# A change to a kernel

A Trainium2 kernel in Tile for eight cores. Each change is traced through the code before it is run; then its result is given, and at the end why.

## The inputs

From the reference program:

~~~python
kernel_name = 'mk_sandwich_d1_jaxref_r4_80e32a'
~~~

The reference program's inputs, by name, type and shape, before any split over the cores:

~~~text
L0_attn_x: bfloat16 [8, 512, 256]
L0_attn_Wq: bfloat16 [256, 256]
L0_attn_bq: bfloat16 [256]
L0_attn_Wk: bfloat16 [256, 256]
L0_attn_bk: bfloat16 [256]
L0_attn_Wv: bfloat16 [256, 256]
L0_attn_bv: bfloat16 [256]
L0_attn_gamma: bfloat16 [1]
L0_ffn_W1: bfloat16 [8, 256, 1024]
L0_ffn_b1: bfloat16 [8, 1024]
L0_ffn_W2: bfloat16 [8, 1024, 256]
L0_ffn_b2: bfloat16 [8, 256]
L0_ffn_gate_W: bfloat16 [256, 8]
L0_ffn_shared_W: bfloat16 [256, 256]
L0_ffn_shared_b: bfloat16 [256]
L0_ffn_gamma: bfloat16 [256]
L0_ffn_beta: bfloat16 [256]
~~~

## The kernel

This version passes the check below. Parts that the changes do not touch are left out, as marked.

~~~python
from contextlib import ExitStack
import concourse.bass as bass
import concourse.tile as tile
from concourse import mybir
from concourse.libnrt import PhysicalAddress, get_dma_mask_from_physical, logical_to_physical_core_id
ACT = mybir.ActivationFunctionType
OP = mybir.AluOpType
AX = mybir.AxisListType
F32 = mybir.dt.float32
BF = mybir.dt.bfloat16
U32 = mybir.dt.uint32
I32 = mybir.dt.int32
F16 = mybir.dt.float16
POOL = mybir.EngineType.Pool
T, D, E, H = 4, 256, 8, 1024
NC = 8
NS = 1024
def input_shard_spec():
    return {"L0_attn_x": (("core_a", "core_b", "hbm"), None, None)}
def kernel(tc: tile.TileContext, ins: dict, outs: list) -> None:
    nc = tc.nc
    out = outs[0]
# ... lines 23 to 31 left out
    ):
        front = ExitStack()
        F = front.enter_context(tc.sbuf_pool(name="front", bufs=1))
        fpsum = ExitStack()
        pools = {1: fpsum.enter_context(tc.psum_pool(name="ps", bufs=7))}
        PW = fpsum.enter_context(tc.psum_pool(name="pw", bufs=1))
        def psum(shape, dt=F32, name="ps"):
            return pools[1].tile(shape, dt, name=name, tag=name)
        def psum2(shape, dt=F32, name="p2"):
            return pools[2].tile(shape, dt, name=name, tag=name)
        def warm(n, prev=None):
            for _ in range(n):
                i = nc.tensor.matmul(wps[:], ones[:], wide[:], start=True, stop=True)
                if prev is not None:
                    after(i, prev)
                prev = i
            return i
        def after(i, j):
            tc.add_manual_dep(i.ins, j.ins.name, mybir.DependencyInfo(mybir.DependencyClass.NoSync, mybir.DependencyReason.DATA),
                              reason="order on one engine")
            return i
        x = P.tile([128, T, D], BF, name="x")
        xr = x_in[0].rearrange("(t p) d -> p t d", p=128)
        wqk = F.tile([128, 4, D], BF, name="wqk")
        wv = F.tile([128, 2, D], BF, name="wv")
        wrow = F.tile([128, 2 * D], BF, name="wrow")
        nc.vector.memset(wrow[:], 0.0)
        gw = P.tile([128, 2, E], BF, name="gw")
        gam = P.tile([128, 1], BF, name="gam")
        vr = P.tile([128, 128], BF, name="vr")
        sw = P.tile([128, 2, D], BF, name="sw")
        b2 = P.tile([128, D], BF, name="b2")
        sb = P.tile([128, D], BF, name="sb")
        fgam = P.tile([128, D], BF, name="fgam")
        fbet = P.tile([128, D], BF, name="fbet")
# ... lines 67 to 75 left out
        w1 = [P.tile([128, 2, H], BF, name=f"w1_{e}") for e in range(E)]
        w2 = [P.tile([128, 8, D], BF, name=f"w2_{e}") for e in range(E)]
        nc.scalar.preload_act_table(ACT.Sqrt)
        ones = P.tile([128, 128], BF, name="ones")
        nc.vector.memset(ones[:], 1.0)
        wide = F.tile([128, 512], BF, name="wide")
        nc.vector.memset(wide[:], 0.0)
        wz = wide[:, 0:128]
        wps = PW.tile([128, 512], F32, name="wps")
        warm(5)
        idb = P.tile([128, 128], BF, name="idb")
# ... lines 87 to 89 left out
        xa = F.tile([128, T, D + 1], BF, name="xa")
        nc.gpsimd.memset(xa[:, :, D:D + 1], 1.0)
        eps5 = P.tile([128, 1], F32, name="eps5")
        nc.vector.memset(eps5[:], 1e-5)
        eps6 = P.tile([128, 1], BF, name="eps6")
        nc.vector.memset(eps6[:], 1e-6)
        srow = F.tile([128, D + 1], BF, name="srow")
        arow = F.tile([128, 2 * D], BF, name="arow")
        drow = F.tile([128, 2 * D], BF, name="drow")
        for row in (srow, arow, drow, b2, sb):
            nc.vector.memset(row[:], 0.0)
        idh = P.tile([128, 128], BF, name="idh")
# ... lines 102 to 112 left out
        tri = P.tile([128, 128], BF, name="tri")
        nc.gpsimd.affine_select(out=tri[:], in_=ones[:], compare_op=OP.is_gt, fill=0.0, base=0,
                                pattern=[[1, 128]], channel_multiplier=-1)
        ioS = P.tile([128, 512], F16, name="ioS")
        nc.gpsimd.iota(ioS[:], pattern=[[1, 512]], base=0, channel_multiplier=0, allow_small_or_imprecise_dtypes=True)
        M = P.tile([128, T, 2, 2], BF, name="M")
        nc.gpsimd.iota(M[:, :, :, 0], pattern=[[0, T * 2]], base=0, channel_multiplier=1, allow_small_or_imprecise_dtypes=True)
        combT = P.tile([128, 512], BF, name="combT")
        nc.gpsimd.memset(combT[:], 0.0)
        X3 = F.tile([128, 512], BF, name="X3")
        U3 = F.tile([128, D], BF, name="U3")
        ugh = F.tile([128, 2, 3, E], BF, name="ugh")
# ... lines 125 to 127 left out
        xs = P.tile([128, T, 2, 512], BF, name="xs")
        nc.gpsimd.memset(xs[:, :, :, 256:512], 0.0)
        ye = [P.tile([128, 2, 512], BF, name=f"ye{i}") for i in range(2)]
        for i in range(2):
            nc.gpsimd.memset(ye[i][:], 0.0)
        io8 = P.tile([128, T, 2, E], F32, name="io8")
        nc.gpsimd.iota(io8[:], pattern=[[0, T], [0, 2], [1, E]], base=0, channel_multiplier=0,
                       allow_small_or_imprecise_dtypes=True)
        manual = ExitStack()
        manual.enter_context(tc.manual_schedule(engines={mybir.EngineType.PE, mybir.EngineType.DVE, mybir.EngineType.Activation}))
        mv = P.tile([128, T, 2], F32, name="mv")
        sts = P.tile([128, T, 6], F32, name="sts")
        for t in range(T + 1):
            if t < T:
                nc.vector.bn_stats(sts[:, t, :], x[:, t, :])
            if t > 0:
                nc.vector.bn_aggr(mv[:, t - 1, :], sts[:, t - 1, :])
        xT = F.tile([128, 2, 512], BF, name="xT")
        W = F.tile([128, 2, 2 * D], BF, name="W")
# ... lines 147 to 152 left out
        for c in range(2):
            tp = psum([128, 512], BF)
            for b in range(4):
                nc.tensor.transpose(tp[:, b * 128:(b + 1) * 128], wqk[:, b, c * 128:(c + 1) * 128], idb[:])
            tps.append(tp)
        nc.scalar.copy(xT[:, 0, :], tps[0][:])
        sd = P.tile([128, T], F32, name="sd")
        nc.scalar.activation(sd[:], mv[:, :, 1], ACT.Sqrt, bias=eps5[:, 0:1])
        for c in range(2):
            nc.scalar.copy(W[:, c, :], tps[2 + c][:])
        warm(2)
        r1 = P.tile([128, T], F32, name="r1")
        nc.vector.reciprocal(r1[:], sd[:])
        for t in range(T):
            nc.vector.tensor_scalar(xa[:, t, 0:D], x[:, t, :], mv[:, t, 0:1], r1[:, t:t + 1], OP.subtract, OP.mult)
        S = F.tile([128, 2, D + 1], BF, name="S")
        sps = [psum([128 if m < 2 else 1, D + 1]) for m in range(3)]
        for t in range(T):
            for m in range(3):
# ... lines 172 to 175 left out
        rm = P.tile([128, 2], F32, name="rm")
# ... lines 177 to 180 left out
        gamf = P.tile([128, 1], F32, name="gamf")
        nc.vector.tensor_copy(gamf[:], gam[:])
        rmh = P.tile([128, 2, 2], BF, name="rmh")
        nc.vector.tensor_copy(rmh[:, 0, :], rm[:])
        nc.vector.tensor_sub(rmh[:, 1, :], rm[:], rmh[:, 0, :])
        wvg = F.tile([128, 2, D + 1], BF, name="wvg")
# ... lines 187 to 201 left out
        cols = P.tile([128, 82], F32, name="cols")
        nc.vector.tensor_copy(cols[:], tp[:, 0:82])
        nc.vector.tensor_scalar_mul(wvg[:, :, D], cols[:, 80:82], gamf[:, 0:1])
        bvb = P.tile([128, 2], BF, name="bvb")
        nc.vector.tensor_copy(bvb[:], cols[:, 80:82])
        A = F.tile([128, 2, 2 * D], BF, name="A")
        Dm = F.tile([128, 2, 2 * D], BF, name="Dm")
        aps = [psum([128, 512]), psum([128, 512]), psum([1, 512])]
        for k in range(2):
            nc.tensor.matmul(aps[2][:], S[:, k, D:D + 1], W[:, k, :], start=k == 0, stop=False)
        nc.tensor.matmul(aps[2][:], srow[:, D:D + 1], wrow[:], start=False, stop=True)
        nc.scalar.copy(arow[0:1, :], aps[2][:])
        ws = P.tile([128, 3], F32, name="ws")
        rh = P.tile([128, 2, 18], BF, name="rh")
        gwc = P.tile([128, 2, 9], F32, name="gwc")
        gm = P.tile([128, E], F32, name="gm")
# ... lines 218 to 223 left out
        for m in range(2):
            for k in range(2):
                nc.tensor.matmul(aps[m][:], S[:, k, m * 128:(m + 1) * 128], W[:, k, :], start=k == 0, stop=False)
            nc.tensor.matmul(aps[m][:], srow[:, m * 128:(m + 1) * 128], wrow[:], start=False, stop=True)
            nc.scalar.copy(A[:, m, :], aps[m][:])
            nc.vector.tensor_mul(Dm[:, m, :], aps[m][:], W[:, m, :])
            if m == 0:
                nc.gpsimd.tensor_mul(drow[0:1, :], arow[0:1, :], wrow[0:1, :])
        warm(1)
        gps = []
        for b in range(2):
            gp = psum([128, D])
            for k in range(2):
                nc.tensor.matmul(gp[:], W[:, k, D + b * 128:D + (b + 1) * 128], A[:, k, 0:D], start=k == 0, stop=False)
            nc.tensor.matmul(gp[:], wrow[:, D + b * 128:D + (b + 1) * 128], arow[:, 0:D], start=False, stop=True)
            gps.append(gp)
        nq = psum([128, 4])
        for c in (2, 3, 0, 1):
            for k in range(2):
                nc.tensor.matmul(nq[:, c:c + 1], Dm[:, k, c * 128:(c + 1) * 128], ones[:, 0:1], start=k == 0, stop=False)
            nc.tensor.matmul(nq[:, c:c + 1], drow[:, c * 128:(c + 1) * 128], ones[:, 0:1], start=False, stop=True)
        s4 = P.tile([128, 4], F32, name="s4")
        nc.scalar.activation(s4[:], nq[:], ACT.Sqrt)
        ik = P.tile([128, 2], F32, name="ik")
        nc.vector.reciprocal(ik[:], s4[:, 2:4])
        Gs = F.tile([128, 2, D], BF, name="Gs")
        nc.scalar.activation(Gs[:, 0, :], gps[0][:], ACT.Identity, scale=ik[:, 0:1])
        nc.vector.tensor_scalar_mul(Gs[:, 1, :], gps[1][:], ik[:, 1:2])
        lp = psum([128, T, 9])
        for t in range(T):
            for c in range(2):
                for q in range(2):
                    nc.tensor.matmul(lp[:, t, :], xT[:, c, t * 128:(t + 1) * 128], rh[:, c, q * 9:q * 9 + 9], start=c == 0 and q == 0, stop=c == 1 and q == 1)
        warm(1)
        ups = []
        for b in range(2):
            up = psum([128, D + 1])
            for j in range(2):
                nc.tensor.matmul(up[:], Gs[:, j, b * 128:(b + 1) * 128], wvg[:, j, :], start=j == 0, stop=j == 1)
            ups.append(up)
        ts = psum([128, 2])
        for b in range(2):
            for j in range(2):
                nc.tensor.matmul(ts[:, b:b + 1], Gs[:, j, b * 128:(b + 1) * 128], ones[:, 0:1], start=j == 0, stop=False)
            nc.tensor.matmul(ts[:, b:b + 1], arow[:, b * 128:(b + 1) * 128], eps6[:], start=False, stop=True)
        bs = psum([128, 1])
        for b in range(2):
            nc.tensor.matmul(bs[:], ones[:], bvb[:, b:b + 1], start=b == 0, stop=b == 1)
        l0 = P.tile([128, T, 9], F32, name="l0")
        nc.vector.tensor_copy(l0[:], lp[:])
        rd = P.tile([128, 2], F32, name="rd")
        nc.vector.scalar_tensor_tensor(rd[:], s4[:, 0:2], float(D), ts[:], OP.mult, OP.add)
        C3 = P.tile([128, T, 2], F32, name="C3")
        nc.vector.tensor_copy(C3[:, :, 0], sd[:])
        nc.vector.reciprocal(rd[:], rd[:])
        UT = F.tile([128, 2, D], BF, name="UT")
        nc.scalar.activation(UT[:, 0, :], ups[0][:, 0:D], ACT.Identity, scale=rd[:, 0:1])
        nc.vector.tensor_scalar_mul(UT[:, 1, :], ups[1][:, 0:D], rd[:, 1:2])
        nc.vector.scalar_tensor_tensor(C3[:, :, 1], sd[:], bs[:, 0:1], l0[:, :, E], OP.mult, OP.add)
        T3 = P.tile([128, 2, 2], F32, name="T3")
        for b in range(2):
            nc.vector.tensor_mul(T3[:, b, 0:1], ups[b][:, D:D + 1], rd[:, b:b + 1])
        nc.vector.scalar_tensor_tensor(T3[:, :, 1], s4[:, 0:2], gamf[:, 0:1], rd[:], OP.mult, OP.mult)
        CR = P.tile([128, T, 2, 3], BF, name="CR")
        UR = P.tile([128, 2, 2, 3], BF, name="UR")
        nc.vector.tensor_copy(CR[:, :, :, 0], C3[:])
        nc.vector.tensor_copy(UR[:, :, :, 0], T3[:])
        nc.vector.tensor_copy(CR[:, :, :, 2], C3[:])
        nc.vector.tensor_sub(CR[:, :, :, 1], C3[:], CR[:, :, :, 0])
        nc.vector.tensor_copy(UR[:, :, :, 1], T3[:])
        nc.vector.tensor_sub(UR[:, :, :, 2], T3[:], UR[:, :, :, 0])
        CRf = CR[:].rearrange("p t i j -> p t (i j)")
        URf = UR[:].rearrange("p b i j -> p b (i j)")
        warm(2)
        U = F.tile([128, 2, D], BF, name="U")
        ups = [psum([128, D], BF) for _ in range(2)]
        for b in range(2):
            for m in range(2):
                nc.tensor.transpose(ups[m][:, b * 128:(b + 1) * 128], UT[:, b, m * 128:(m + 1) * 128], idb[:])
        warm(1)
        nc.scalar.copy(U[:, 0, :], ups[0][:])
        nc.vector.tensor_copy(U[:, 1, :], ups[1][:])
        xtp = psum([6, 512], BF)
        for t in range(T):
            nc.tensor.transpose(xtp[:, t * 128:(t + 1) * 128], CRf[:, t, :], idb[:])
        utp = psum([6, D], BF)
        for b in range(2):
            nc.tensor.transpose(utp[:, b * 128:(b + 1) * 128], URf[:, b, :], idb[:])
        nc.scalar.copy(X3[0:6, :], xtp[:])
        nc.vector.tensor_copy(U3[0:6, :], utp[:])
        sde = P.tile([128, T], F32, name="sde")
        nc.vector.tensor_scalar(sde[:], mv[:, :, 1], 1e-5, 1e-5, OP.add, OP.mult)
        x1 = P.tile([128, T, D], F32, name="x1")
        mvz = P.tile([128, T, 2], F32, name="mvz")
        ug = psum([128, 3, E])
        zs = [psum([128, D]) for t in range(T)]
        for t in range(2):
            nc.tensor.matmul(zs[t][:], idb[:], x[:, t, :], start=True, stop=False)
        for m in range(2):
            for b in range(2):
                for q in range(2):
                    nc.tensor.matmul(ug[:, m, :], UT[:, b, m * 128:(m + 1) * 128], rh[:, b, q * 9:q * 9 + E], start=b == 0 and q == 0, stop=b == 1 and q == 1)
        for b in range(2):
            for q in range(2):
                nc.tensor.matmul(ug[0:6, 2, :], URf[:, b, :], rh[:, b, q * 9:q * 9 + E], start=b == 0 and q == 0, stop=b == 1 and q == 1)
        nc.vector.tensor_copy(ugh[:, 0, 0:2, :], ug[:, 0:2, :])
        nc.vector.tensor_copy(ugh[0:6, 0, 2, :], ug[0:6, 2, :])
        nc.vector.tensor_sub(ugh[:, 1, 0:2, :], ug[:, 0:2, :], ugh[:, 0, 0:2, :])
        nc.vector.tensor_sub(ugh[0:6, 1, 2, :], ug[0:6, 2, :], ugh[0:6, 0, 2, :])
        for t in range(T):
            zp = zs[t]
            if t >= 2:
                nc.tensor.matmul(zp[:], idb[:], x[:, t, :], start=True, stop=False)
            for k in range(2):
                nc.tensor.matmul(zp[:], xT[:, k, t * 128:(t + 1) * 128], U[:, k, :], start=False, stop=False)
            nc.tensor.matmul(zp[:], X3[:, t * 128:(t + 1) * 128], U3[:], start=False, stop=True)
            st = R.tile([128, 6], F32, name="st")
            nc.vector.bn_stats(st[:], zp[:])
            nc.vector.bn_aggr(mvz[:, t, :], st[:])
        vz = P.tile([128, T], F32, name="vz")
        nc.vector.tensor_add(vz[:], mvz[:, :, 1], sde[:])
        sdz = P.tile([128, T], F32, name="sdz")
        nc.scalar.activation(sdz[:], vz[:], ACT.Sqrt)
        la = psum([128, T, E])
        for t in range(T):
            for q in range(2):
                for k in range(2):
                    nc.tensor.matmul(la[:, t, :], xT[:, k, t * 128:(t + 1) * 128], ugh[:, q, k, :], start=q == 0 and k == 0, stop=False)
                nc.tensor.matmul(la[:, t, :], X3[:, t * 128:(t + 1) * 128], ugh[:, q, 2, :], start=False, stop=q == 1)
        warm(6)
        rz = P.tile([128, T], F32, name="rz")
        nc.vector.reciprocal(rz[:], sdz[:])
        mx = P.tile([128, T, 8], F32, name="mx")
        ix = P.tile([128, T, 8], U32, name="ix")
        v2 = P.tile([128, T], F32, name="v2")
        xb = P.tile([128, T], F32, name="xb")
        qs = P.tile([128, T], F32, name="qs")
        m2 = P.tile([128, T], F32, name="m2")
        m2q = P.tile([128, T], F32, name="m2q")
        lg = P.tile([128, T, E], F32, name="lg")
        for t in range(T):
            nc.vector.scalar_tensor_tensor(x1[:, t, :], zs[t][:], rz[:, t:t + 1], x[:, t, :], OP.mult, OP.add)
            sq = P.tile([128, D], BF, name=f"sq{t}")
            nc.scalar.activation(sq[:], x1[:, t, :], ACT.Square, accum_out=qs[:, t:t + 1])
            for _ in range(4):
                nc.tensor.matmul(wps[:, 0:D], ones[:], sq[:], start=True, stop=True)
            if t == 0:
                nc.vector.tensor_mul(xb[:], mvz[:, :, 0], rz[:])
                nc.vector.tensor_add(lg[:], la[:], l0[:, :, 0:E])
                nc.vector.tensor_add(m2[:], mv[:, :, 0], xb[:])
                nc.vector.tensor_tensor(lg[:], lg[:], rz[:].unsqueeze(2).broadcast_to([128, T, E]), OP.mult)
                nc.vector.tensor_mul(m2q[:], m2[:], m2[:])
            if t == 1:
                nc.vector.tensor_add(lg[:], lg[:], l0[:, :, 0:E])
            if t == 2:
                for u in range(T):
                    nc.vector.max(mx[:, u, :], lg[:, u, :])
        for t in range(T):
            nc.vector.max_index(ix[:, t, :], mx[:, t, :], lg[:, t, :])
        x1c = P.tile([128, T, D], F32, name="x1c")
        for t in range(T):
            nc.gpsimd.tensor_scalar(x1c[:, t, :], x1[:, t, :], xb[:, t:t + 1], None, OP.subtract)
        nc.vector.scalar_tensor_tensor(v2[:], qs[:], 1.0 / D, m2q[:], OP.mult, OP.subtract)
        sd2 = P.tile([128, T], F32, name="sd2")
        nc.scalar.activation(sd2[:], v2[:], ACT.Sqrt, bias=eps5[:, 0:1])
        ixf = P.tile([128, T, 2], F32, name="ixf")
        nc.vector.tensor_copy(ixf[:], ix[:, :, 0:2])
        r2 = P.tile([128, T], F32, name="r2")
        nc.vector.reciprocal(r2[:], sd2[:])
        nb2 = P.tile([128, T], F32, name="nb2")
        nc.vector.scalar_tensor_tensor(nb2[:], m2[:], -1.0, r2[:], OP.mult, OP.mult)
        x2 = P.tile([128, T, D], BF, name="x2")
        for t in range(2):
            nc.scalar.activation(x2[:, t, :], x1[:, t, :], ACT.Identity, bias=nb2[:, t:t + 1], scale=r2[:, t:t + 1])
        nc.scalar.preload_act_table_set("gelu_and_others")
        oh = P.tile([128, T, 2, E], F32, name="oh")
        nc.vector.tensor_tensor(oh[:], io8[:], ixf[:].unsqueeze(3).broadcast_to([128, T, 2, E]), OP.is_equal)
        mask = P.tile([128, T, E], BF, name="mask")
        nc.vector.tensor_add(mask[:], oh[:, :, 0, :], oh[:, :, 1, :])
        pp = psum([128, T, E])
        nc.tensor.matmul(pp[:], tri[:], mask[:], start=True, stop=False)
        ltk = P.tile([128, T, 2, E], BF, name="ltk")
        nc.vector.tensor_tensor(ltk[:], io8[:], ixf[:].unsqueeze(3).broadcast_to([128, T, 2, E]), OP.is_gt)
        lt = P.tile([128, T, E], BF, name="lt")
        dl = P.tile([128, T], F32, name="dl")
        nc.vector.tensor_sub(dl[:], mx[:, :, 0], mx[:, :, 1])
        nc.vector.tensor_add(lt[:], ltk[:, :, 0, :], ltk[:, :, 1, :])
        nc.vector.tensor_mul(dl[:], dl[:], r2[:])
        nc.tensor.matmul(pp[:], ones[:], lt[:], start=False, stop=True)
        for t in (2, 3):
            nc.vector.tensor_scalar(x2[:, t, :], x1[:, t, :], m2[:, t:t + 1], r2[:, t:t + 1], OP.subtract, OP.mult)
        no_ = psum([128, T, E])
        nc.tensor.matmul(no_[:], ones[:], lt[:], start=True, stop=True)
        nd = psum([128, T + 1, E])
        nc.tensor.matmul(nd[:, 0, :], wz, mask[:, 0, :], start=True, stop=True)
        for t in range(1, T + 1):
            for u in range(t):
                nc.tensor.matmul(nd[:, t, :], ones[:], mask[:, u, :], start=u == 0, stop=u == t - 1)
        warm(4)
        pm = P.tile([128, T, 2, E], F32, name="pm")
        nc.vector.tensor_tensor(pm[:], oh[:], pp[:].unsqueeze(2).broadcast_to([128, T, 2, E]), OP.mult)
        offs = P.tile([1, E], I32, name="offs")
        nc.vector.tensor_scalar(offs[:], nd[0:1, T, :], 1.0, None, OP.max)
        pos = P.tile([128, T, 2], F32, name="pos")
        nc.vector.reduce_sum(pos[:], pm[:], axis=AX.X)
        ofo = P.tile([1, E, 2, T], I32, name="ofo")
# ... lines 430 to 434 left out
        def ld(ap, es, lo, hi):
            return nc.values_load_multi_w_load_instructions(ap, engines=es, min_val=lo, max_val=hi,
                                                            skip_runtime_bounds_check_because=why)[1]
        nn = {}
        vals = {}
        def load_extents(k, d=1):
            if d == 1:
                vals[k] = ld(offs[0:1, :], [ety[k]], 1, 512)
            regs = [engs[k].shape_register((d - 1) * E + i) for i in range(E)]
            for g in (0, 4):
                engs[k].move_shape(regs[g:g + 4], [[(1, v)] if d == 1 else [(1, v), (512, 2)] for v in vals[k][g:g + 4]])
            nn[k, d] = regs
        def sh(ap, k, e, d=1):
            return ap.shape_from_register(nn[k, d][e])
# ... lines 449 to 454 left out
        L = stack.enter_context(tc.sbuf_pool(name="late", bufs=1))
        every = [L.tile([128, NC, D], BF, name=f"every{t}") for t in range(T)]
        CT = P.tile([128, T, 2, 128], BF, name="CT")
        cc = stack.enter_context(tc.collective(replica_groups=[list(range(NC))], shared_outs=[ev[:] for ev in every], sems=T))
        def aux(shape, dt=F32):
            return pools[3].tile(shape, dt, name="aux", tag="aux")
        yT = [P.tile([128, 2, 512], BF, name=f"yT{t}") for t in range(T)]
        Ps = [[P.tile([128, 256], BF, name=f"Ps{t}{i}") for i in range(2)] for t in range(T)]
        xe = [P.tile([128, 2, 512], BF, name=f"xe{i}") for i in range(4)]
        hTs = [P.tile([128, 8, 512], BF, name=f"hT{i}") for i in range(2)]
        def fill(n):
            wp_ = psum([128, 512])
            for _ in range(n):
                nc.tensor.matmul(wp_[:], ones[:], ioS[:].bitcast(BF), start=True, stop=True)
        for t in range(T):
            for i in range(2):
                (nc.gpsimd if t == 3 and i else nc.vector).tensor_scalar(Ps[t][i][:], ioS[:, 0:256], pos[:, t, i:i + 1], None, OP.is_equal)
        P3 = P.tile([128, 256], BF, name="P3")
        nc.vector.tensor_add(P3[:], Ps[3][0][:], Ps[3][1][:])
        load_extents("pe")
        load_extents("act")
        th = P.tile([128, T], F32, name="th")
        nc.scalar.activation(th[:], dl[:], ACT.Tanh, scale=0.5)
        oo = {}
        def load_offsets(e):
            oo[e] = ld(ofo[0:1, e, :, :].rearrange("p a t -> p (a t)"), [ety["dve"]], 0, 384)
        def at(ap, e, a, t):
            return ap[:, :, 0:128] if (e, t)[a] == 0 else ap[:, :, bass.ds(oo[e][a * T + t], 128)]
        def gather(e):
            load_offsets(e)
            for t in range(T):
                nc.vector.tensor_copy(at(xe[e % 4], e, 1, t), at(xs[:, t, :, :], e, 0, t))
        load_offsets(0)
        for t in range(T):
            gp = psum([128, 2, 256])
            for k in range(2):
                sel = [P3] if t == 3 else Ps[t]
                for i, q in enumerate(sel):
                    nc.tensor.matmul(gp[:, k, :], x2[:, t, k * 128:(k + 1) * 128], q[:], start=i == 0, stop=i == len(sel) - 1)
            nc.vector.tensor_copy(at(xe[0], 0, 1, t), gp[:, :, 0:128])
            nc.scalar.copy(xs[:, t, :, 0:256], gp[:])
        def pack1(e, t):
            nc.vector.tensor_copy(at(yT[t], e, 0, t), at(ye[e % 2], e, 1, t))
        def pack(e):
            for t in range(T):
                pack1(e, t)
        def stage1(e, c):
            hp = psum([128, 512])
            for k in range(2):
                nc.tensor.matmul(sh(hp[:], "pe", e), w1[e][:, k, c * 128:(c + 1) * 128], sh(xe[e % 4][:, k, :], "pe", e), start=k == 0, stop=k == 1)
            nc.scalar.activation(sh(hTs[e % 2][:, c, :], "act", e), sh(hp[:], "act", e), ACT.Gelu, bias=cols[:, e * 8 + c:e * 8 + c + 1])
        yp = {}
        def stage2(e, c):
            if c == 0:
                yp[e] = psum2([128, 2, 512])
            for d in range(2):
                nc.tensor.matmul(sh(yp[e][:, d, :], "pe", e), w2[e][:, c, d * 128:(d + 1) * 128], sh(hTs[e % 2][:, c, :], "pe", e), start=c == 0, stop=c == 7)
            if c == 7:
                nc.vector.tensor_copy(sh(ye[e % 2][:], "dve", e, 2), sh(yp.pop(e)[:], "dve", e, 2))
                if e < E - 1:
                    pack(e)
# ... lines 516 to 518 left out
        wk = P.tile([128, T, 2], F32, name="wk")
# ... lines 520 to 522 left out
        cm = P.tile([128, T, 2, E], F32, name="cm")
        nc.gpsimd.tensor_tensor(cm[:], oh[:], wk[:].unsqueeze(3).broadcast_to([128, T, 2, E]), OP.mult)
        comb = P.tile([128, T, E], BF, name="comb")
        nc.gpsimd.tensor_add(comb[:], cm[:, :, 0, :], cm[:, :, 1, :])
        gsh = P.tile([128, T, D], BF, name="gsh")
        x2T = P.tile([128, 2, 512], BF, name="x2T")
        km = P.tile([128, T, 2, 2], F32, name="km")
        def slots():
            kp = aux([128, T, 2, 2])
            for t in range(T):
                for h in range(2):
                    for i in range(2):
                        nc.tensor.matmul(kp[:, t, h, :], Ps[t][i][:, h * 128:(h + 1) * 128], M[:, t, i, :], start=i == 0, stop=i == 1)
            nc.vector.tensor_copy(km[:], kp[:])
            for t in range(T):
                for h in range(2):
                    nc.gpsimd.tensor_scalar(CT[:, t, h, :], ioS[:, 0:128], km[:, t, h, 0:1], km[:, t, h, 1:2], OP.is_equal, OP.mult)
        def shared(h):
            sp = aux([128, 2, D])
            for i in range(2):
                t = h * 2 + i
                for c in range(2):
                    nc.tensor.matmul(sp[:, i, :], x2T[:, c, t * 128:(t + 1) * 128], sw[:, c, :], start=c == 0, stop=False)
                nc.tensor.matmul(sp[:, i, :], ones[:], sb[:], start=False, stop=True)
            nc.scalar.activation(gsh[:, h * 2:h * 2 + 2, :], sp[:], ACT.Gelu)
        def flip(c):
            tp = aux([128, 512], BF)
            for t in range(T):
                nc.tensor.transpose(tp[:, t * 128:(t + 1) * 128], x2[:, t, c * 128:(c + 1) * 128], idb[:])
            nc.vector.tensor_copy(x2T[:, c, :], tp[:])
        def flip_comb():
            tp = aux([E, 512], BF)
            for t in range(T):
                nc.tensor.transpose(tp[:, t * 128:(t + 1) * 128], comb[:, t, :], idb[:])
            nc.vector.tensor_copy(combT[0:E, :], tp[:])
        LAG = 3
        extra = {14: slots, 18: lambda: flip(0), 21: lambda: flip(1), 26: lambda: shared(0), 34: lambda: shared(1), 42: flip_comb}
# ... lines 560 to 573 left out
        ys = P.tile([128, T, 2, D], BF, name="ys")
        accs = [pa.tile([128, D], F32, name="acc", tag="acc") for t in range(T)]
# ... lines 576 to 578 left out
        o = P.tile([128, T, D], BF, name="o")
        f = P.tile([128, T, D], BF, name="f")
        outr = out.rearrange("r (t p) d -> t p r d", p=128)
        mvs = P.tile([128, 2, T, 2], F32, name="mvs")
        sds = P.tile([128, 2, T], F32, name="sds")
        rs = P.tile([128, 2, T], F32, name="rs")
        nbs = P.tile([128, 2, T], F32, name="nbs")
        sts2 = P.tile([128, 2, T, 6], F32, name="sts2")
        tps2 = {}
        class tail:
            def pk(t):
                pack1(E - 1, t)
            def un(t):
                tps2[t] = tp = pt.tile([128, 2, D], BF, name="tp", tag="tp")
                for h in range(2):
                    for d in range(2):
                        nc.tensor.transpose(tp[:, h, d * 128:(d + 1) * 128], yT[t][:, d, h * 128:(h + 1) * 128], idb[:])
            def cp(t):
                if t == 1:
                    nc.vector.tensor_copy(ys[:, t, :, :], tps2[t][:])
                else:
                    nc.scalar.copy(ys[:, t, :, :], tps2[t][:])
            def cb(t):
                for h in range(2):
                    nc.tensor.matmul(accs[t][:], CT[:, t, h, :], ys[:, t, h, :], start=False, stop=h == 1)
            def bn0(t):
                nc.vector.bn_stats(sts2[:, 0, t, :], accs[t][:])
            def bn1(t):
                nc.vector.bn_stats(sts2[:, 1, t, :], f[:, t, :])
            def ag0(t, n=0):
                nc.vector.bn_aggr(mvs[:, n, t, :], sts2[:, n, t, :])
            def rt0(t, n=0):
                nc.scalar.activation(sds[:, n, t:t + 1], mvs[:, n, t, 1:2], ACT.Sqrt, bias=eps5[:, 0:1])
            def inv0(t, n=0):
                nc.vector.reciprocal(rs[:, n, t:t + 1], sds[:, n, t:t + 1])
            def nb0(t, n=0):
                nc.vector.scalar_tensor_tensor(nbs[:, n, t:t + 1], mvs[:, n, t, 0:1], -1.0, rs[:, n, t:t + 1], OP.mult, OP.mult)
            def nrm(t):
                if t == 3:
                    nc.vector.tensor_scalar(f[:, t, :], accs[t][:], mvs[:, 0, t, 0:1], rs[:, 0, t:t + 1], OP.subtract, OP.mult)
                else:
                    nc.scalar.activation(f[:, t, :], accs[t][:], ACT.Identity, bias=nbs[:, 0, t:t + 1], scale=rs[:, 0, t:t + 1])
            def mul(t):
                (nc.gpsimd if t in (1, 2) else nc.vector).tensor_mul(f[:, t, :], f[:, t, :], fgam[:])
            def add(t):
                (nc.gpsimd if t == 1 else nc.vector).tensor_add(f[:, t, :], f[:, t, :], fbet[:])
            def ag1(t):
                tail.ag0(t, 1)
            def rt1(t):
                tail.rt0(t, 1)
            def inv1(t):
                tail.inv0(t, 1)
            def nb1(t):
                tail.nb0(t, 1)
            def last(t):
                if t < 2:
                    nc.scalar.activation(f[:, t, :], f[:, t, :], ACT.Identity, bias=nbs[:, 1, t:t + 1], scale=rs[:, 1, t:t + 1])
                else:
                    nc.vector.tensor_scalar(f[:, t, :], f[:, t, :], mvs[:, 1, t, 0:1], rs[:, 1, t:t + 1], OP.subtract, OP.mult)
            def fin(t):
                (nc.vector if t == 3 else nc.gpsimd).tensor_add(o[:, t, :], f[:, t, :], x1c[:, t, :])
# ... lines 640 to 668 left out
~~~

## The check

Each version is built for the chip and then run in the instruction-level simulator with its race detector on. The run must end, and the outputs must be finite and agree with the reference within bounds. A version can fail by a data race, a semaphore race, a deadlock, NaN or inf, wrong values, a read of memory that it has not written, or a refusal by the build. The simulator fills memory that was never written with NaN and refuses most reads of bytes that still belong to an earlier tile. Tile gives a tile its slot at its first write; tiles of one tag take their slots in the order in which the code first writes them, while other ready work may be reordered; a deadlock over slots is found when the kernel is built.

## Change 1, to the kernel above

~~~diff
--- before.py
+++ after.py
@@ -137,11 +137,26 @@
         manual.enter_context(tc.manual_schedule(engines={mybir.EngineType.PE, mybir.EngineType.DVE, mybir.EngineType.Activation}))
         mv = P.tile([128, T, 2], F32, name="mv")
         sts = P.tile([128, T, 6], F32, name="sts")
-        for t in range(T + 1):
-            if t < T:
-                nc.vector.bn_stats(sts[:, t, :], x[:, t, :])
-            if t > 0:
-                nc.vector.bn_aggr(mv[:, t - 1, :], sts[:, t - 1, :])
+        sd = P.tile([128, T], F32, name="sd")
+        r1 = P.tile([128, T], F32, name="r1")
+        def norm1(t):
+            nc.vector.tensor_scalar(xa[:, t, 0:D], x[:, t, :], mv[:, t, 0:1], r1[:, t:t + 1], OP.subtract, OP.mult)
+        for t in range(2):
+            nc.vector.bn_stats(sts[:, t, :], x[:, t, :])
+        for t in range(2):
+            nc.vector.bn_aggr(mv[:, t, :], sts[:, t, :])
+        nc.scalar.activation(sd[:, 0:2], mv[:, 0:2, 1], ACT.Sqrt, bias=eps5[:, 0:1])
+        nc.vector.bn_stats(sts[:, 2, :], x[:, 2, :])
+        nc.vector.reciprocal(r1[:, 0:2], sd[:, 0:2])
+        nc.vector.bn_stats(sts[:, 3, :], x[:, 3, :])
+        for t in (2, 3):
+            nc.vector.bn_aggr(mv[:, t, :], sts[:, t, :])
+        nc.scalar.activation(sd[:, 2:4], mv[:, 2:4, 1], ACT.Sqrt, bias=eps5[:, 0:1])
+        norm1(0)
+        norm1(1)
+        nc.vector.reciprocal(r1[:, 2:4], sd[:, 2:4])
+        norm1(2)
+        norm1(3)
         xT = F.tile([128, 2, 512], BF, name="xT")
         W = F.tile([128, 2, 2 * D], BF, name="W")
         tps = []
@@ -156,15 +171,8 @@
                 nc.tensor.transpose(tp[:, b * 128:(b + 1) * 128], wqk[:, b, c * 128:(c + 1) * 128], idb[:])
             tps.append(tp)
         nc.scalar.copy(xT[:, 0, :], tps[0][:])
-        sd = P.tile([128, T], F32, name="sd")
-        nc.scalar.activation(sd[:], mv[:, :, 1], ACT.Sqrt, bias=eps5[:, 0:1])
         for c in range(2):
             nc.scalar.copy(W[:, c, :], tps[2 + c][:])
-        warm(2)
-        r1 = P.tile([128, T], F32, name="r1")
-        nc.vector.reciprocal(r1[:], sd[:])
-        for t in range(T):
-            nc.vector.tensor_scalar(xa[:, t, 0:D], x[:, t, :], mv[:, t, 0:1], r1[:, t:t + 1], OP.subtract, OP.mult)
         S = F.tile([128, 2, D + 1], BF, name="S")
         sps = [psum([128 if m < 2 else 1, D + 1]) for m in range(3)]
         for t in range(T):
@@ -204,7 +212,7 @@
         nc.vector.tensor_scalar_mul(wvg[:, :, D], cols[:, 80:82], gamf[:, 0:1])
         bvb = P.tile([128, 2], BF, name="bvb")
         nc.vector.tensor_copy(bvb[:], cols[:, 80:82])
-        A = F.tile([128, 2, 2 * D], BF, name="A")
+        A = F.tile([128, 2, D], BF, name="A")
         Dm = F.tile([128, 2, 2 * D], BF, name="Dm")
         aps = [psum([128, 512]), psum([128, 512]), psum([1, 512])]
         for k in range(2):
@@ -225,100 +233,114 @@
             for k in range(2):
                 nc.tensor.matmul(aps[m][:], S[:, k, m * 128:(m + 1) * 128], W[:, k, :], start=k == 0, stop=False)
             nc.tensor.matmul(aps[m][:], srow[:, m * 128:(m + 1) * 128], wrow[:], start=False, stop=True)
-            nc.scalar.copy(A[:, m, :], aps[m][:])
-            nc.vector.tensor_mul(Dm[:, m, :], aps[m][:], W[:, m, :])
+            nc.scalar.copy(A[:, m, :], aps[m][:, 0:D])
+            nc.vector.tensor_mul(Dm[:, m, D:], aps[m][:, D:], W[:, m, D:])
             if m == 0:
                 nc.gpsimd.tensor_mul(drow[0:1, :], arow[0:1, :], wrow[0:1, :])
-        warm(1)
+        s4 = P.tile([128, 4], F32, name="s4")
+        ik = P.tile([128, 2], F32, name="ik")
+        def squares(nq, c0):
+            for i in range(2):
+                c = slice((c0 + i) * 128, (c0 + i) * 128 + 128)
+                for k in range(2):
+                    nc.tensor.matmul(nq[:, i:i + 1], Dm[:, k, c], ones[:, 0:1], start=k == 0, stop=False)
+                nc.tensor.matmul(nq[:, i:i + 1], drow[:, c], ones[:, 0:1], start=False, stop=True)
+            nc.scalar.activation(s4[:, c0:c0 + 2], nq[:], ACT.Sqrt)
+        nqk = psum([128, 2])
+        squares(nqk, 2)
+        nc.vector.reciprocal(ik[:], s4[:, 2:4])
+        for m in range(2):
+            nc.vector.tensor_mul(Dm[:, m, 0:D], aps[m][:, 0:D], W[:, m, 0:D])
         gps = []
         for b in range(2):
             gp = psum([128, D])
             for k in range(2):
-                nc.tensor.matmul(gp[:], W[:, k, D + b * 128:D + (b + 1) * 128], A[:, k, 0:D], start=k == 0, stop=False)
+                nc.tensor.matmul(gp[:], W[:, k, D + b * 128:D + (b + 1) * 128], A[:, k, :], start=k == 0, stop=False)
             nc.tensor.matmul(gp[:], wrow[:, D + b * 128:D + (b + 1) * 128], arow[:, 0:D], start=False, stop=True)
             gps.append(gp)
-        nq = psum([128, 4])
-        for c in (2, 3, 0, 1):
-            for k in range(2):
-                nc.tensor.matmul(nq[:, c:c + 1], Dm[:, k, c * 128:(c + 1) * 128], ones[:, 0:1], start=k == 0, stop=False)
-            nc.tensor.matmul(nq[:, c:c + 1], drow[:, c * 128:(c + 1) * 128], ones[:, 0:1], start=False, stop=True)
-        s4 = P.tile([128, 4], F32, name="s4")
-        nc.scalar.activation(s4[:], nq[:], ACT.Sqrt)
-        ik = P.tile([128, 2], F32, name="ik")
-        nc.vector.reciprocal(ik[:], s4[:, 2:4])
         Gs = F.tile([128, 2, D], BF, name="Gs")
         nc.scalar.activation(Gs[:, 0, :], gps[0][:], ACT.Identity, scale=ik[:, 0:1])
         nc.vector.tensor_scalar_mul(Gs[:, 1, :], gps[1][:], ik[:, 1:2])
+        nqq = psum([128, 2])
+        squares(nqq, 0)
         lp = psum([128, T, 9])
         for t in range(T):
             for c in range(2):
                 for q in range(2):
                     nc.tensor.matmul(lp[:, t, :], xT[:, c, t * 128:(t + 1) * 128], rh[:, c, q * 9:q * 9 + 9], start=c == 0 and q == 0, stop=c == 1 and q == 1)
-        warm(1)
+        bs = psum([128, 1])
+        for b in range(2):
+            nc.tensor.matmul(bs[:], ones[:], bvb[:, b:b + 1], start=b == 0, stop=b == 1)
+        l0 = P.tile([128, T, 9], F32, name="l0")
+        nc.vector.tensor_copy(l0[:], lp[:])
+        C3 = P.tile([128, T, 2], F32, name="C3")
+        nc.vector.tensor_copy(C3[:, :, 0], sd[:])
+        nc.vector.scalar_tensor_tensor(C3[:, :, 1], sd[:], bs[:, 0:1], l0[:, :, E], OP.mult, OP.add)
+        CR = P.tile([128, T, 2, 3], BF, name="CR")
+        nc.vector.tensor_copy(CR[:, :, :, 0], C3[:])
+        nc.vector.tensor_copy(CR[:, :, :, 2], C3[:])
+        nc.vector.tensor_sub(CR[:, :, :, 1], C3[:], CR[:, :, :, 0])
+        CRf = CR[:].rearrange("p t i j -> p t (i j)")
+        ts = psum([128, 2])
+        for b in range(2):
+            for j in range(2):
+                nc.tensor.matmul(ts[:, b:b + 1], Gs[:, j, b * 128:(b + 1) * 128], ones[:, 0:1], start=j == 0, stop=False)
+            nc.tensor.matmul(ts[:, b:b + 1], arow[:, b * 128:(b + 1) * 128], eps6[:], start=False, stop=True)
         ups = []
         for b in range(2):
             up = psum([128, D + 1])
             for j in range(2):
                 nc.tensor.matmul(up[:], Gs[:, j, b * 128:(b + 1) * 128], wvg[:, j, :], start=j == 0, stop=j == 1)
             ups.append(up)
-        ts = psum([128, 2])
-        for b in range(2):
-            for j in range(2):
-                nc.tensor.matmul(ts[:, b:b + 1], Gs[:, j, b * 128:(b + 1) * 128], ones[:, 0:1], start=j == 0, stop=False)
-            nc.tensor.matmul(ts[:, b:b + 1], arow[:, b * 128:(b + 1) * 128], eps6[:], start=False, stop=True)
-        bs = psum([128, 1])
-        for b in range(2):
-            nc.tensor.matmul(bs[:], ones[:], bvb[:, b:b + 1], start=b == 0, stop=b == 1)
-        l0 = P.tile([128, T, 9], F32, name="l0")
-        nc.vector.tensor_copy(l0[:], lp[:])
         rd = P.tile([128, 2], F32, name="rd")
         nc.vector.scalar_tensor_tensor(rd[:], s4[:, 0:2], float(D), ts[:], OP.mult, OP.add)
-        C3 = P.tile([128, T, 2], F32, name="C3")
-        nc.vector.tensor_copy(C3[:, :, 0], sd[:])
         nc.vector.reciprocal(rd[:], rd[:])
+        xtp = psum([6, 512], BF)
+        for t in range(T):
+            nc.tensor.transpose(xtp[:, t * 128:(t + 1) * 128], CRf[:, t, :], idb[:])
+        T3 = P.tile([128, 2, 2], F32, name="T3")
+        nc.vector.scalar_tensor_tensor(T3[:, :, 1], s4[:, 0:2], gamf[:, 0:1], rd[:], OP.mult, OP.mult)
         UT = F.tile([128, 2, D], BF, name="UT")
         nc.scalar.activation(UT[:, 0, :], ups[0][:, 0:D], ACT.Identity, scale=rd[:, 0:1])
         nc.vector.tensor_scalar_mul(UT[:, 1, :], ups[1][:, 0:D], rd[:, 1:2])
-        nc.vector.scalar_tensor_tensor(C3[:, :, 1], sd[:], bs[:, 0:1], l0[:, :, E], OP.mult, OP.add)
-        T3 = P.tile([128, 2, 2], F32, name="T3")
+        nc.scalar.copy(X3[0:6, :], xtp[:])
         for b in range(2):
             nc.vector.tensor_mul(T3[:, b, 0:1], ups[b][:, D:D + 1], rd[:, b:b + 1])
-        nc.vector.scalar_tensor_tensor(T3[:, :, 1], s4[:, 0:2], gamf[:, 0:1], rd[:], OP.mult, OP.mult)
-        CR = P.tile([128, T, 2, 3], BF, name="CR")
         UR = P.tile([128, 2, 2, 3], BF, name="UR")
-        nc.vector.tensor_copy(CR[:, :, :, 0], C3[:])
         nc.vector.tensor_copy(UR[:, :, :, 0], T3[:])
-        nc.vector.tensor_copy(CR[:, :, :, 2], C3[:])
-        nc.vector.tensor_sub(CR[:, :, :, 1], C3[:], CR[:, :, :, 0])
         nc.vector.tensor_copy(UR[:, :, :, 1], T3[:])
         nc.vector.tensor_sub(UR[:, :, :, 2], T3[:], UR[:, :, :, 0])
-        CRf = CR[:].rearrange("p t i j -> p t (i j)")
         URf = UR[:].rearrange("p b i j -> p b (i j)")
-        warm(2)
+        warm(1)
         U = F.tile([128, 2, D], BF, name="U")
         ups = [psum([128, D], BF) for _ in range(2)]
-        for b in range(2):
-            for m in range(2):
+        for m in range(2):
+            for b in range(2):
                 nc.tensor.transpose(ups[m][:, b * 128:(b + 1) * 128], UT[:, b, m * 128:(m + 1) * 128], idb[:])
-        warm(1)
-        nc.scalar.copy(U[:, 0, :], ups[0][:])
-        nc.vector.tensor_copy(U[:, 1, :], ups[1][:])
-        xtp = psum([6, 512], BF)
-        for t in range(T):
-            nc.tensor.transpose(xtp[:, t * 128:(t + 1) * 128], CRf[:, t, :], idb[:])
+        nc.vector.tensor_copy(U[:, 0, :], ups[0][:])
+        nc.scalar.copy(U[:, 1, :], ups[1][:])
         utp = psum([6, D], BF)
         for b in range(2):
             nc.tensor.transpose(utp[:, b * 128:(b + 1) * 128], URf[:, b, :], idb[:])
-        nc.scalar.copy(X3[0:6, :], xtp[:])
         nc.vector.tensor_copy(U3[0:6, :], utp[:])
         sde = P.tile([128, T], F32, name="sde")
         nc.vector.tensor_scalar(sde[:], mv[:, :, 1], 1e-5, 1e-5, OP.add, OP.mult)
         x1 = P.tile([128, T, D], F32, name="x1")
         mvz = P.tile([128, T, 2], F32, name="mvz")
+        vz = P.tile([128, T], F32, name="vz")
+        sdz = P.tile([128, T], F32, name="sdz")
+        rz = P.tile([128, T], F32, name="rz")
+        mx = P.tile([128, T, 8], F32, name="mx")
+        ix = P.tile([128, T, 8], U32, name="ix")
+        v2 = P.tile([128, T], F32, name="v2")
+        zs = [psum([128, D]) for t in range(T)]
+        for t in range(T):
+            nc.tensor.matmul(zs[t][:], idb[:], x[:, t, :], start=True, stop=False)
+        for t in range(T):
+            for k in range(2):
+                nc.tensor.matmul(zs[t][:], xT[:, k, t * 128:(t + 1) * 128], U[:, k, :], start=False, stop=False)
+            nc.tensor.matmul(zs[t][:], X3[:, t * 128:(t + 1) * 128], U3[:], start=False, stop=True)
         ug = psum([128, 3, E])
-        zs = [psum([128, D]) for t in range(T)]
-        for t in range(2):
-            nc.tensor.matmul(zs[t][:], idb[:], x[:, t, :], start=True, stop=False)
         for m in range(2):
             for b in range(2):
                 for q in range(2):
@@ -326,24 +348,25 @@
         for b in range(2):
             for q in range(2):
                 nc.tensor.matmul(ug[0:6, 2, :], URf[:, b, :], rh[:, b, q * 9:q * 9 + E], start=b == 0 and q == 0, stop=b == 1 and q == 1)
+        stz = P.tile([128, T, 6], F32, name="stz")
+        A0, B0 = slice(0, 2), slice(2, 4)
+        def rootz(h):
+            nc.vector.tensor_add(vz[:, h], mvz[:, h, 1], sde[:, h])
+            nc.scalar.activation(sdz[:, h], vz[:, h], ACT.Sqrt)
+        nc.vector.bn_stats(stz[:, 0, :], zs[0][:])
+        nc.vector.bn_stats(stz[:, 1, :], zs[1][:])
+        nc.vector.bn_aggr(mvz[:, 0, :], stz[:, 0, :])
+        nc.vector.bn_aggr(mvz[:, 1, :], stz[:, 1, :])
+        nc.vector.bn_stats(stz[:, 2, :], zs[2][:])
+        rootz(A0)
         nc.vector.tensor_copy(ugh[:, 0, 0:2, :], ug[:, 0:2, :])
         nc.vector.tensor_copy(ugh[0:6, 0, 2, :], ug[0:6, 2, :])
         nc.vector.tensor_sub(ugh[:, 1, 0:2, :], ug[:, 0:2, :], ugh[:, 0, 0:2, :])
         nc.vector.tensor_sub(ugh[0:6, 1, 2, :], ug[0:6, 2, :], ugh[0:6, 0, 2, :])
-        for t in range(T):
-            zp = zs[t]
-            if t >= 2:
-                nc.tensor.matmul(zp[:], idb[:], x[:, t, :], start=True, stop=False)
-            for k in range(2):
-                nc.tensor.matmul(zp[:], xT[:, k, t * 128:(t + 1) * 128], U[:, k, :], start=False, stop=False)
-            nc.tensor.matmul(zp[:], X3[:, t * 128:(t + 1) * 128], U3[:], start=False, stop=True)
-            st = R.tile([128, 6], F32, name="st")
-            nc.vector.bn_stats(st[:], zp[:])
-            nc.vector.bn_aggr(mvz[:, t, :], st[:])
-        vz = P.tile([128, T], F32, name="vz")
-        nc.vector.tensor_add(vz[:], mvz[:, :, 1], sde[:])
-        sdz = P.tile([128, T], F32, name="sdz")
-        nc.scalar.activation(sdz[:], vz[:], ACT.Sqrt)
+        nc.vector.bn_stats(stz[:, 3, :], zs[3][:])
+        nc.vector.bn_aggr(mvz[:, 2, :], stz[:, 2, :])
+        nc.vector.reciprocal(rz[:, A0], sdz[:, A0])
+        nc.vector.bn_aggr(mvz[:, 3, :], stz[:, 3, :])
         la = psum([128, T, E])
         for t in range(T):
             for q in range(2):
@@ -351,35 +374,33 @@
                     nc.tensor.matmul(la[:, t, :], xT[:, k, t * 128:(t + 1) * 128], ugh[:, q, k, :], start=q == 0 and k == 0, stop=False)
                 nc.tensor.matmul(la[:, t, :], X3[:, t * 128:(t + 1) * 128], ugh[:, q, 2, :], start=False, stop=q == 1)
         warm(6)
-        rz = P.tile([128, T], F32, name="rz")
-        nc.vector.reciprocal(rz[:], sdz[:])
-        mx = P.tile([128, T, 8], F32, name="mx")
-        ix = P.tile([128, T, 8], U32, name="ix")
-        v2 = P.tile([128, T], F32, name="v2")
         xb = P.tile([128, T], F32, name="xb")
         qs = P.tile([128, T], F32, name="qs")
         m2 = P.tile([128, T], F32, name="m2")
         m2q = P.tile([128, T], F32, name="m2q")
         lg = P.tile([128, T, E], F32, name="lg")
-        for t in range(T):
+        def residual(t):
             nc.vector.scalar_tensor_tensor(x1[:, t, :], zs[t][:], rz[:, t:t + 1], x[:, t, :], OP.mult, OP.add)
             sq = P.tile([128, D], BF, name=f"sq{t}")
             nc.scalar.activation(sq[:], x1[:, t, :], ACT.Square, accum_out=qs[:, t:t + 1])
             for _ in range(4):
                 nc.tensor.matmul(wps[:, 0:D], ones[:], sq[:], start=True, stop=True)
-            if t == 0:
-                nc.vector.tensor_mul(xb[:], mvz[:, :, 0], rz[:])
-                nc.vector.tensor_add(lg[:], la[:], l0[:, :, 0:E])
-                nc.vector.tensor_add(m2[:], mv[:, :, 0], xb[:])
-                nc.vector.tensor_tensor(lg[:], lg[:], rz[:].unsqueeze(2).broadcast_to([128, T, E]), OP.mult)
-                nc.vector.tensor_mul(m2q[:], m2[:], m2[:])
-            if t == 1:
-                nc.vector.tensor_add(lg[:], lg[:], l0[:, :, 0:E])
-            if t == 2:
-                for u in range(T):
-                    nc.vector.max(mx[:, u, :], lg[:, u, :])
+        residual(0)
+        rootz(B0)
+        residual(1)
+        nc.vector.tensor_add(lg[:], la[:], l0[:, :, 0:E])
+        nc.vector.reciprocal(rz[:, B0], sdz[:, B0])
+        residual(2)
+        nc.vector.tensor_tensor(lg[:], lg[:], rz[:].unsqueeze(2).broadcast_to([128, T, E]), OP.mult)
+        nc.vector.tensor_mul(xb[:], mvz[:, :, 0], rz[:])
+        residual(3)
+        nc.vector.tensor_add(lg[:], lg[:], l0[:, :, 0:E])
+        nc.vector.tensor_add(m2[:], mv[:, :, 0], xb[:])
+        for t in range(T):
+            nc.vector.max(mx[:, t, :], lg[:, t, :])
         for t in range(T):
             nc.vector.max_index(ix[:, t, :], mx[:, t, :], lg[:, t, :])
+        nc.vector.tensor_mul(m2q[:], m2[:], m2[:])
         x1c = P.tile([128, T, D], F32, name="x1c")
         for t in range(T):
             nc.gpsimd.tensor_scalar(x1c[:, t, :], x1[:, t, :], xb[:, t:t + 1], None, OP.subtract)
@@ -388,30 +409,31 @@
         nc.scalar.activation(sd2[:], v2[:], ACT.Sqrt, bias=eps5[:, 0:1])
         ixf = P.tile([128, T, 2], F32, name="ixf")
         nc.vector.tensor_copy(ixf[:], ix[:, :, 0:2])
+        dl = P.tile([128, T], F32, name="dl")
+        nc.vector.tensor_sub(dl[:], mx[:, :, 0], mx[:, :, 1])
+        oh = P.tile([128, T, 2, E], F32, name="oh")
+        nc.vector.tensor_tensor(oh[:], io8[:], ixf[:].unsqueeze(3).broadcast_to([128, T, 2, E]), OP.is_equal)
+        ltk = P.tile([128, T, 2, E], BF, name="ltk")
+        nc.vector.tensor_tensor(ltk[:], io8[:], ixf[:].unsqueeze(3).broadcast_to([128, T, 2, E]), OP.is_gt)
+        mask = P.tile([128, T, E], BF, name="mask")
+        nc.vector.tensor_add(mask[:], oh[:, :, 0, :], oh[:, :, 1, :])
         r2 = P.tile([128, T], F32, name="r2")
         nc.vector.reciprocal(r2[:], sd2[:])
+        lt = P.tile([128, T, E], BF, name="lt")
+        nc.vector.tensor_add(lt[:], ltk[:, :, 0, :], ltk[:, :, 1, :])
         nb2 = P.tile([128, T], F32, name="nb2")
         nc.vector.scalar_tensor_tensor(nb2[:], m2[:], -1.0, r2[:], OP.mult, OP.mult)
         x2 = P.tile([128, T, D], BF, name="x2")
         for t in range(2):
             nc.scalar.activation(x2[:, t, :], x1[:, t, :], ACT.Identity, bias=nb2[:, t:t + 1], scale=r2[:, t:t + 1])
         nc.scalar.preload_act_table_set("gelu_and_others")
-        oh = P.tile([128, T, 2, E], F32, name="oh")
-        nc.vector.tensor_tensor(oh[:], io8[:], ixf[:].unsqueeze(3).broadcast_to([128, T, 2, E]), OP.is_equal)
-        mask = P.tile([128, T, E], BF, name="mask")
-        nc.vector.tensor_add(mask[:], oh[:, :, 0, :], oh[:, :, 1, :])
         pp = psum([128, T, E])
         nc.tensor.matmul(pp[:], tri[:], mask[:], start=True, stop=False)
-        ltk = P.tile([128, T, 2, E], BF, name="ltk")
-        nc.vector.tensor_tensor(ltk[:], io8[:], ixf[:].unsqueeze(3).broadcast_to([128, T, 2, E]), OP.is_gt)
-        lt = P.tile([128, T, E], BF, name="lt")
-        dl = P.tile([128, T], F32, name="dl")
-        nc.vector.tensor_sub(dl[:], mx[:, :, 0], mx[:, :, 1])
-        nc.vector.tensor_add(lt[:], ltk[:, :, 0, :], ltk[:, :, 1, :])
+        nc.tensor.matmul(pp[:], ones[:], lt[:], start=False, stop=True)
+        def norm2(t):
+            nc.vector.tensor_scalar(x2[:, t, :], x1[:, t, :], m2[:, t:t + 1], r2[:, t:t + 1], OP.subtract, OP.mult)
+        norm2(2)
         nc.vector.tensor_mul(dl[:], dl[:], r2[:])
-        nc.tensor.matmul(pp[:], ones[:], lt[:], start=False, stop=True)
-        for t in (2, 3):
-            nc.vector.tensor_scalar(x2[:, t, :], x1[:, t, :], m2[:, t:t + 1], r2[:, t:t + 1], OP.subtract, OP.mult)
         no_ = psum([128, T, E])
         nc.tensor.matmul(no_[:], ones[:], lt[:], start=True, stop=True)
         nd = psum([128, T + 1, E])
@@ -466,11 +488,7 @@
             wp_ = psum([128, 512])
             for _ in range(n):
                 nc.tensor.matmul(wp_[:], ones[:], ioS[:].bitcast(BF), start=True, stop=True)
-        for t in range(T):
-            for i in range(2):
-                (nc.gpsimd if t == 3 and i else nc.vector).tensor_scalar(Ps[t][i][:], ioS[:, 0:256], pos[:, t, i:i + 1], None, OP.is_equal)
         P3 = P.tile([128, 256], BF, name="P3")
-        nc.vector.tensor_add(P3[:], Ps[3][0][:], Ps[3][1][:])
         load_extents("pe")
         load_extents("act")
         th = P.tile([128, T], F32, name="th")
@@ -484,15 +502,32 @@
             load_offsets(e)
             for t in range(T):
                 nc.vector.tensor_copy(at(xe[e % 4], e, 1, t), at(xs[:, t, :, :], e, 0, t))
-        load_offsets(0)
-        for t in range(T):
-            gp = psum([128, 2, 256])
+        gps = []
+        for t in range(T):
+            gp = (aux if t == 3 else psum)([128, 2, 256])
+            gps.append(gp)
             for k in range(2):
                 sel = [P3] if t == 3 else Ps[t]
                 for i, q in enumerate(sel):
                     nc.tensor.matmul(gp[:, k, :], x2[:, t, k * 128:(k + 1) * 128], q[:], start=i == 0, stop=i == len(sel) - 1)
-            nc.vector.tensor_copy(at(xe[0], 0, 1, t), gp[:, :, 0:128])
-            nc.scalar.copy(xs[:, t, :, 0:256], gp[:])
+        def select(eng, t, i):
+            eng.tensor_scalar(Ps[t][i][:], ioS[:, 0:256], pos[:, t, i:i + 1], None, OP.is_equal)
+        def first(t):
+            nc.vector.tensor_copy(at(xe[0], 0, 1, t), gps[t][:, :, 0:128])
+            nc.scalar.copy(xs[:, t, :, 0:256], gps[t][:])
+        select(nc.gpsimd, 3, 1)
+        for t in range(2):
+            for i in range(2):
+                select(nc.vector, t, i)
+        norm2(3)
+        select(nc.vector, 2, 0)
+        select(nc.vector, 2, 1)
+        load_offsets(0)
+        first(0)
+        select(nc.vector, 3, 0)
+        nc.vector.tensor_add(P3[:], Ps[3][0][:], Ps[3][1][:])
+        for t in range(1, T):
+            first(t)
         def pack1(e, t):
             nc.vector.tensor_copy(at(yT[t], e, 0, t), at(ye[e % 2], e, 1, t))
         def pack(e):
@@ -556,7 +591,7 @@
                 nc.tensor.transpose(tp[:, t * 128:(t + 1) * 128], comb[:, t, :], idb[:])
             nc.vector.tensor_copy(combT[0:E, :], tp[:])
         LAG = 3
-        extra = {14: slots, 18: lambda: flip(0), 21: lambda: flip(1), 26: lambda: shared(0), 34: lambda: shared(1), 42: flip_comb}
+        extra = {15: slots, 23: lambda: flip(0), 31: lambda: flip(1), 39: lambda: shared(0), 47: lambda: shared(1), 55: flip_comb}
         for g in range(64 + LAG):
             if g < 64:
                 stage1(g // 8, g % 8)
~~~

### Trace

1. Hunks in diff order.
   - Norm: `sd`, `r1` and `xa` come from half-width steps and `norm1`. One `warm(2)` goes.
   - `A` shrinks to [128,2,D].
   - `Dm` is written in two halves. `nq` becomes `nqk` and `nqq` on tag `ps`, both through `squares`.
   - `bs`, `l0`, `C3`, `CR` and `xtp` move earlier, and `ts` goes ahead of `ups`. The two `U` copies swap engines.
   - The four `zs` groups are issued before `ug`. `stz` replaces the `st` tile, and `rootz` works on halves.
   - `residual(t)` replaces the loop. `lg`, `xb`, `m2` and `m2q` are reordered.
   - `dl`, `oh`, `ltk`, `mask` and `lt` move earlier. `norm2(2)` is separated from `norm2(3)`.
   - The `Ps` and `P3` writers are removed from before the gather. Gather tiles go to a list `gps`, with t=3 on `aux`. `select`, `first` and `norm2(3)` follow.
   - The `extra` keys become 15, 23, 31, 39, 47, 55.

2. Norm hunk. `mv[:, 0:2]` is aggregated, then `sd[:, 0:2]`, then `r1[:, 0:2]`. `norm1(0)` and `norm1(1)` come after that. The second half has `bn_aggr` for 2 and 3, `sd[:, 2:4]`, `r1[:, 2:4]`, then `norm1(2)` and `norm1(3)`. Every column is written before its reader, and `eps5` is set well above.

3. `A` at half width: does a printed reader go past column 255? The copy takes `aps[m][:, 0:D]` and the only printed use is `A[:, k, :]` as a 256-wide moving operand into `gp` [128,256]. The widths agree. The row `arow` stays 512 wide for `drow`.

4. `Dm` halves. `squares(nqk, 2)` uses columns 256:384 and 384:512, which `Dm[:, m, D:]` wrote for m=0 and m=1. `squares(nqq, 0)` uses 0:128 and 128:256, written by the later pair of muls. Within one `nq` bank, column 0's group finishes (2 matmuls plus the `drow` one) before column 1 starts. The Trainium skill says a first matmul clears the written-bits of the whole bank, not its data, so column 0's finished sum survives. `s4[:, 2:4]` precedes `ik`, and `s4[:, 0:2]` precedes `rd`.

5. Slots of tag `ps`, seven. Order: `aps` three, `nqk`, `gps` two, `nqq` make seven. `lp` then needs one back, and `aps[2]` was drained into `arow`. `bs` needs another: `aps[0]`'s last reader is the low `Dm` mul, issued on DVE before the `Gs` scaling and dependent only on finished sums. `ts` and the two `ups` take what `aps[1]`, `nqk` and `gps[0]` give back. `xtp` follows `gps[1]`, read by the DVE `Gs` mul. Does PE wait there on a DVE line that itself needs a later PE line? `CRf` needs `l0` and `bs` only, both earlier on PE. No cycle shows.

6. Middle. The second `ups` pair and `utp` reuse the slots of `nqq`, `lp` and `bs`, whose readers are earlier. `zs` takes four, `ug` a fifth and `la` a sixth; `ugh` copies drain `ug` without needing `la`. Each `zs[t]` is its own bank, so a start on `zs[1]` does not clear `zs[0]`'s bits while it is still accumulating.

7. `rootz(A0)` reads `mvz[:, 0:2]` after its two `bn_aggr`s, and `sde` is above. `rz[:, 0:2]` precedes `residual(0)` and `residual(1)`. `rootz(B0)` follows `bn_aggr` of 2 and 3, and `rz[:, 2:4]` precedes `residual(2)`. The full-width `lg` multiply and `xb` come after both halves. `m2` precedes `m2q`, which precedes `v2`. All closed.

8. Routing. `ixf` precedes `oh` and `ltk`; these precede `mask` and `lt`; `pp` uses both afterwards. `dl` is subtracted before it is scaled by `r2`. Only `norm2(2)` now runs before the gather section, so `x2[:, 3, :]` is still unwritten there.

9. Gather, by hand. The loop is plain code, not a function body, so its matmuls are traced as Python reaches them. At t=0, k=0, `sel = Ps[0]`, and the first line emitted is `nc.tensor.matmul(gp[:, k, :], x2[:, t, k * 128:(k + 1) * 128], q[:], ...)` with `q = Ps[0][0]`. Who has written `Ps[0][0]` by then? The old writer loop, `(nc.gpsimd if t == 3 and i else nc.vector).tensor_scalar(Ps[t][i][:], ...)`, is deleted above. The new writer is `select(nc.vector, t, i)`, reached only after all 14 gather matmuls are emitted (4 each for t=0,1,2 and 2 for t=3).

10. Could the dependency tracking turn the order round? It builds read-after-write from the accesses traced so far, and a matmul traced with no earlier writer gets no wait. The later `select` then becomes a write-after-read, ordered behind the matmul. `manual_schedule` on PE, DVE and Activation fixes the engine order, and no printed line gives it a way to make an earlier read wait for a later write. So the read of `Ps[0][0]` comes ahead of any data on every schedule.

11. Middle and last trips. At t=2, `Ps[2][0]` and `Ps[2][1]` are in the same state. At t=3, `sel = [P3]`, whose only writer is the `tensor_add` after `select(nc.vector, 3, 0)`, and the stationary operand `x2[:, 3, ...]` is written only by `norm2(3)`, also later. Each trip reads bytes nobody wrote. The tiles are distinct names from `P`, so no older value under the same name could stand in.

12. The t=3 tile: `aux` uses `pools[3]`, whose opening is in left-out lines. Not decided here.

13. `extra`: the keys lie below 67, with `slots` first and `shared` after both flips. When `combT` is read is in left-out lines, but 55 still falls inside the loop.

14. Weighing. The early hunks close with writers before readers and with slots that drain. The gather reads `Ps`, `P3` and `x2[:, 3, :]` before their writers on every schedule. The first is `Ps[0][0]`, never written at all, which the simulator should refuse or fill with NaN. A refusal at build, because the tile has no slot at its read, is the lesser possibility. The forecast is a read of unwritten memory.

Verdict before the run: it reads memory that it has not written, or goes out of bounds (chance of passing: 6 in 100).

### Result

The version read memory that it had not written, or went out of bounds.

~~~text
concourse.bass_interp.WorkerFailure: Worker process crashed during simulation: 1 (exit code 1), 2 (exit code 1), 3 (exit code 1), 4 (exit code 1), 5 (exit code 1), 6 (exit code 1), 7 (exit code 1), 8 (exit code 1)
Worker 1 raised RuntimeError: Attempt to read data for sbuf tensor Ps00_688 (id: 128) accessed memory that's uninitialized
(The other workers' errors are in this exception's `raised`, and on stderr.)
~~~

## Trying a fix

Step 9 found this fault. Tensor `Ps00_688` in the message is likely `Ps[0][0]`, read by the first gather matmul before `select(nc.vector, 0, 0)`. A repair must issue each trip's matmuls after its selects, and those of t=3 after `P3` and `norm2(3)`, yet ahead of `first(t)`; this also mends step 11's reads.

~~~diff
--- before.py
+++ after.py
@@ -504,5 +504,5 @@
                 nc.vector.tensor_copy(at(xe[e % 4], e, 1, t), at(xs[:, t, :, :], e, 0, t))
         gps = []
-        for t in range(T):
+        def collect(t):
             gp = (aux if t == 3 else psum)([128, 2, 256])
             gps.append(gp)
@@ -524,8 +524,10 @@
         select(nc.vector, 2, 1)
         load_offsets(0)
+        collect(0)
         first(0)
         select(nc.vector, 3, 0)
         nc.vector.tensor_add(P3[:], Ps[3][0][:], Ps[3][1][:])
         for t in range(1, T):
+            collect(t)
             first(t)
         def pack1(e, t):
~~~

`collect(0)` now follows the selects of `Ps[0]`, and trips 1 to 3 follow `P3` and `norm2(3)`, so every gather operand has a writer traced before it. The DVE, Activation and PE orders of the change stay as they are. Each `first(t)` drains its tile right after the trip, so the slots add no cycle. The failing run reached simulation, so `aux` was open. A race or a late `combT` in left-out lines remains the risk, and it is small. Chance of passing: 88 in 100.

The patched version passed the check.

The run confirms the order: every gather matmul now follows the writers of its operands, and the check passes (not run on a chip). The patch cures the fault and adds no order beyond those reads. It gives up no part of the change: only the place of the matmuls in the code moves, and the order within PE, DVE and Activation stays. The `extra` keys and the early hunks passed with it, though no run tested them alone.

## Why change 1 failed

The deciding rule is Tile's: dependencies follow the accesses as traced, so a read with no earlier writer gets no wait, and the later write is ordered behind it. The printed `name=f"Ps{t}{i}"` makes the message's `Ps00_688` the tile `Ps[0][0]`. Before the change, the writer loop over `Ps` and the `tensor_add` into `P3` stood above the gather loop, and the loop `for t in (2, 3):` had written `x2[:, 3, :]`.

A chip would be harmed too: by the code's order the gather would multiply stale SBUF bytes, so `xe[0]` and `xs` would hold wrong rows (not run).

The trace in hindsight. Steps 9 and 10 decided it, and both hold, as does the count of 14. Step 11's further reads follow from the same order, but the failing run stopped before it could show them.

Step 14's "never written at all" is too strong: `select(nc.vector, 0, 0)` does write `Ps[0][0]`, but only after the gather has read it.

Step 5's "`CRf` needs `l0` and `bs` only" leaves out `sd`, which `C3` also reads; `sd` is written far earlier by the Activation engine, so that step's conclusion holds. Step 12 rested on left-out lines for `pools[3]`, as did step 13 for `combT`; the patched version settles both for the simulator, since it keeps the `aux` tile and the `extra` keys.

To carry over. When a change moves a tile's writer or its reader, in a helper function or in plain code, check that each read is still traced after the write whose data it needs, because Tile orders a read only behind writes already traced.
